# A change to a kernel

A Trainium2 kernel in Tile for eight cores. Each change is traced through the code before it is run; then its result is given, and at the end why.

## The reference

~~~python
import numpy as np
import jax
import jax.numpy as jnp
def _softmax(x, axis=-1):
    return jax.nn.softmax(x, axis=axis)
def _gelu(x):
    return jax.nn.gelu(x, approximate=True)
def _silu(x):
    return jax.nn.silu(x)
def _sigmoid(x):
    return jax.nn.sigmoid(x)
def _layernorm(x, axis=-1, eps=1e-05):
    m = jnp.mean(x, axis=axis, keepdims=True)
    v = jnp.var(x, axis=axis, keepdims=True)
    return (x - m) / jnp.sqrt(v + eps)
def _scatter_add(tgt, idx, src, axis=0):
    return tgt.at[idx].add(src)
def _segment_sum(src, seg, n):
    return jax.ops.segment_sum(src, seg, n)
kernel_name = 'mk_seq_postln_d1_jaxref_r8_237d5a'
def setup_float32(seed: int=0):
    np.random.seed(seed)
    _w = jnp.asarray
    def _L0_attn_setup():
        import jax, jax.numpy as jnp
        import numpy as np
        NEG_INF = -1e+30
        def rotary_pos_emb(x):
            B, T, H, D = x.shape
            exponents = (jnp.arange(0, D, 2)[:D // 2] // D).astype(jnp.float32)
            freqs = 1.0 / jnp.power(jnp.float32(1000.0), exponents)
            theta = jnp.arange(T, dtype=jnp.float32)[:, None] * freqs[None, :]
            cos = jnp.cos(theta)[None, :, None, :]
            sin = jnp.sin(theta)[None, :, None, :]
            xr = x.astype(jnp.float32).reshape(B, T, H, D // 2, 2)
            x0, x1 = (xr[..., 0], xr[..., 1])
            out = jnp.stack([x0 * cos - x1 * sin, x0 * sin + x1 * cos], axis=-1)
            return out.reshape(B, T, H, D).astype(x.dtype)
        def attention_fwd(x, wq, wk, wv, wo, n_heads=32):
            B, T, C = x.shape
            hd = C // n_heads
            xq = (x @ wq.T).reshape(B, T, n_heads, hd)
            xk = (x @ wk.T).reshape(B, T, n_heads, hd)
            xv = (x @ wv.T).reshape(B, T, n_heads, hd)
            xq = rotary_pos_emb(xq)
            xk = rotary_pos_emb(xk)
            scale = hd ** (-0.5)
            scores = jnp.einsum('bqhd,bkhd->bhqk', xq, xk) * scale
            causal = jnp.tril(jnp.ones((T, T), dtype=bool))
            scores = jnp.where(causal[None, None], scores, NEG_INF)
            probs = jax.nn.softmax(scores.astype(jnp.float32), axis=-1).astype(xq.dtype)
            out = jnp.einsum('bhqk,bkhd->bqhd', probs, xv).reshape(B, T, C)
            return out @ wo.T
        key = jax.random.key(0)
        ks = jax.random.split(key, 5)
        B, T, C = (2, 256, 512)
        s = 0.02
        return {'x': jax.random.normal(ks[0], (B, T, C), jnp.float32), 'wq': jax.random.normal(ks[1], (C, C), jnp.float32) * s, 'wk': jax.random.normal(ks[2], (C, C), jnp.float32) * s, 'wv': jax.random.normal(ks[3], (C, C), jnp.float32) * s, 'wo': jax.random.normal(ks[4], (C, C), jnp.float32) * s}
    _L0_attn_in = _L0_attn_setup()
    def _L0_ffn_setup():
        import jax, jax.numpy as jnp
        import numpy as np
        RMS_EPS = 1e-05
        key = jax.random.key(0)
        k1, k2, k3, k4 = jax.random.split(key, 4)
        B, S, H, I = (1, 256, 512, 1792)
        x = jax.random.normal(k1, (B, S, H), dtype=jnp.float32)
        ln_w = jnp.ones((H,), dtype=jnp.float32)
        gate_w = jax.random.normal(k2, (I, H), dtype=jnp.float32) * 0.02
        up_w = jax.random.normal(k3, (I, H), dtype=jnp.float32) * 0.02
        down_w = jax.random.normal(k4, (H, I), dtype=jnp.float32) * 0.02
        return {'x': x, 'ln_w': ln_w, 'gate_w': gate_w, 'up_w': up_w, 'down_w': down_w}
    _L0_ffn_in = _L0_ffn_setup()
    _d = {'L0_attn_x': _L0_attn_in['x'], 'L0_attn_wq': _L0_attn_in['wq'], 'L0_attn_wk': _L0_attn_in['wk'], 'L0_attn_wv': _L0_attn_in['wv'], 'L0_attn_wo': _L0_attn_in['wo'], 'L0_ffn_ln_w': _L0_ffn_in['ln_w'], 'L0_ffn_gate_w': _L0_ffn_in['gate_w'], 'L0_ffn_up_w': _L0_ffn_in['up_w'], 'L0_ffn_down_w': _L0_ffn_in['down_w']}
    _x0 = _d['L0_attn_x']
    _d['L0_attn_x'] = jax.random.normal(jax.random.fold_in(jax.random.key(0), 1), (2, 1024, 512), dtype=_x0.dtype)
    del _x0
    return _d
def reference_float32(L0_attn_x, L0_attn_wq, L0_attn_wk, L0_attn_wv, L0_attn_wo, L0_ffn_ln_w, L0_ffn_gate_w, L0_ffn_up_w, L0_ffn_down_w):
    def _L0_attn_ref(x, wq, wk, wv, wo):
        import jax, jax.numpy as jnp
        import numpy as np
        NEG_INF = -1e+30
        def rotary_pos_emb(x):
            B, T, H, D = x.shape
            exponents = (jnp.arange(0, D, 2)[:D // 2] // D).astype(jnp.float32)
            freqs = 1.0 / jnp.power(jnp.float32(1000.0), exponents)
            theta = jnp.arange(T, dtype=jnp.float32)[:, None] * freqs[None, :]
            cos = jnp.cos(theta)[None, :, None, :]
            sin = jnp.sin(theta)[None, :, None, :]
            xr = x.astype(jnp.float32).reshape(B, T, H, D // 2, 2)
            x0, x1 = (xr[..., 0], xr[..., 1])
            out = jnp.stack([x0 * cos - x1 * sin, x0 * sin + x1 * cos], axis=-1)
            return out.reshape(B, T, H, D).astype(x.dtype)
        def attention_fwd(x, wq, wk, wv, wo, n_heads=32):
            B, T, C = x.shape
            hd = C // n_heads
            xq = (x @ wq.T).reshape(B, T, n_heads, hd)
            xk = (x @ wk.T).reshape(B, T, n_heads, hd)
            xv = (x @ wv.T).reshape(B, T, n_heads, hd)
            xq = rotary_pos_emb(xq)
            xk = rotary_pos_emb(xk)
            scale = hd ** (-0.5)
            scores = jnp.einsum('bqhd,bkhd->bhqk', xq, xk) * scale
            causal = jnp.tril(jnp.ones((T, T), dtype=bool))
            scores = jnp.where(causal[None, None], scores, NEG_INF)
            probs = jax.nn.softmax(scores.astype(jnp.float32), axis=-1).astype(xq.dtype)
            out = jnp.einsum('bhqk,bkhd->bqhd', probs, xv).reshape(B, T, C)
            return out @ wo.T
        return attention_fwd(x, wq, wk, wv, wo)
    def _L0_ffn_ref(x, ln_w, gate_w, up_w, down_w):
        import jax, jax.numpy as jnp
        import numpy as np
        RMS_EPS = 1e-05
        var = jnp.mean(jnp.square(x), axis=-1, keepdims=True)
        nx = x * jax.lax.rsqrt(var + RMS_EPS) * ln_w
        g = jnp.einsum('bsh,ih->bsi', nx, gate_w)
        u = jnp.einsum('bsh,ih->bsi', nx, up_w)
        return jnp.einsum('bsi,hi->bsh', jax.nn.silu(g) * u, down_w)
    x = L0_attn_x
    x = _layernorm(x + _L0_attn_ref(x, L0_attn_wq, L0_attn_wk, L0_attn_wv, L0_attn_wo), axis=-1)
    x = _layernorm(x + _L0_ffn_ref(x, L0_ffn_ln_w, L0_ffn_gate_w, L0_ffn_up_w, L0_ffn_down_w), axis=-1)
    return x
_drawn_inputs = setup_float32
def setup_float32(seed=0):
    import zlib
    import numpy as np
    out = dict(_drawn_inputs(seed))
    spreads = {'L0_ffn_ln_w': (1.0, 0.2)}
    factors = {'L0_attn_wq': 8.0, 'L0_attn_wk': 8.0, 'L0_attn_wv': 3.126, 'L0_attn_wo': 3.157}
    for name, (base, spread) in spreads.items():
        noise = np.random.default_rng([zlib.crc32(name.encode()), seed]).standard_normal(out[name].shape)
        drawn = base * np.exp(spread * noise) if base else spread * noise
        out[name] = jnp.asarray(drawn.astype(out[name].dtype))
    for name, factor in factors.items():
        out[name] = (out[name] * factor).astype(out[name].dtype)
    return out
def setup_inputs():
    return {k: jnp.asarray(v).astype(jnp.bfloat16) for k, v in setup_float32(0).items()}
def reference(**inputs):
    out = reference_float32(**{k: v.astype(jnp.float32) for k, v in inputs.items()})
    return jax.tree.map(lambda v: v.astype(jnp.bfloat16), out)
~~~

## The kernel

This version passes the check below. Parts that the changes do not touch are left out, as marked.

~~~python
from contextlib import ExitStack
import numpy as np
import concourse.bass as bass
from concourse import mybir
BF = mybir.dt.bfloat16
F32 = mybir.dt.float32
I32 = mybir.dt.int32
AF = mybir.ActivationFunctionType
ALU = mybir.AluOpType
AX = mybir.AxisListType
GROUPS = [list(range(8))]
PSUM = bass.MemoryType.PSUM
EPS = 1e-5
NEG = -1e30
SHIFT = 64.0
FLOOR = 72.0
BOUND = 1.05
ROUNDS = ((0, 2), (1, 3))
NW = 256 + 3 * 896
VMASK = ()
KDMA = (1, 2, 3)
CHUNKS = (0, 2, 1, 3)
def input_shard_spec():
    hg = ("core_a", "core_b")
    return {
        "L0_attn_wq": (hg, None),
        "L0_attn_wk": (hg, None),
        "L0_attn_wv": (hg, None),
        "L0_attn_wo": (hg, "hbm"),
        "L0_ffn_ln_w": (hg,),
        "L0_ffn_gate_w": ("hbm", hg),
        "L0_ffn_up_w": ("hbm", hg),
        "L0_ffn_down_w": (hg, "hbm"),
    }
def _tables():
    t = np.arange(1024, dtype=np.float64)
    rows = np.stack([np.cos(t), np.sin(t), -np.sin(t)])
    return np.ascontiguousarray(rows.reshape(3, 8, 128).transpose(2, 0, 1).reshape(128, 24)).astype(np.float32)
class Step:
    def __init__(self, name, eng, dur, deps, fn, acq, rel, lat):
        self.name, self.eng, self.dur, self.deps, self.fn, self.acq, self.rel, self.lat = name, eng, dur, deps, fn, acq, rel, lat
class Plan:
    SYNC = 0.14
    def __init__(self, slots):
        self.slots = dict(slots)
        self.steps = {}
        self.uses = {}
        self.soft = []
        self.bonus = {}
    def add(self, name, eng, dur, deps=(), fn=None, acq=(), rel=(), lat=0.0):
        assert name not in self.steps, name
        eng = eng if isinstance(eng, dict) else {eng: dur}
        for d in deps:
            assert d in self.steps, (name, d)
        self.steps[name] = Step(name, eng, min(eng.values()), tuple(deps), fn, tuple(acq), tuple(rel), lat)
        for k in rel:
            self.uses[k] = self.uses.get(k, 0) + 1
# ... lines 58 to 67 left out
        before = {s.name: list(s.deps) for s in steps}
# ... lines 69 to 127 left out
def kernel(tc, ins, outs):
# ... lines 129 to 134 left out
    with ExitStack() as st:
        cst = st.enter_context(tc.tile_pool(name="cst", bufs=1))
        wk_pool = st.enter_context(tc.tile_pool(name="work", bufs=2))
        pp = st.enter_context(tc.tile_pool(name="probs", bufs=6))
        ps_sc = st.enter_context(tc.tile_pool(name="ps_sc", bufs=2, space=PSUM))
        ps_pv = st.enter_context(tc.tile_pool(name="ps_pv", bufs=1, space=PSUM))
        ps_mm = st.enter_context(tc.tile_pool(name="ps_mm", bufs=3, space=PSUM))
        warm = cst.tile([1, 2], F32, name="warm")
        nc.vector.memset(warm[:], 0.0)
        zer = cst.tile([128, 272], BF, name="zer")
# ... lines 145 to 148 left out
        xt_in = [cst.tile([128, 2, 512], BF, name=f"xin{c}") for c in range(4)]
        wqkv_n = cst.tile([128, 3, 512], BF, name="wqkv_n")
        for i, w in enumerate((wq, wk, wv)):
            nc.scalar.dma_start(out=wqkv_n[:, i, :], in_=w[:, :])
        tab = cst.tile([128, 3, 8], F32, name="tab")
# ... lines 154 to 160 left out
        lnw1 = cst.tile([128, 1], BF, name="lnw1")
        nc.sync.dma_start(out=lnw1[:], in_=lnw[:].rearrange("(p o) -> p o", o=1))
        wo_n = cst.tile([128, 256], BF, name="wo_n")
        nc.sync.dma_start(out=wo_n[:], in_=wo[:, :])
        gu_n = cst.tile([128, 2, 7, 128], BF, name="gu_n")
        nc.sync.dma_start(out=gu_n[:, 0], in_=gw[:, :].rearrange("(n p) c -> p n c", p=128))
        nc.sync.dma_start(out=gu_n[:, 1], in_=uw[:, :].rearrange("(n p) c -> p n c", p=128))
        d_n = cst.tile([128, 896], BF, name="d_n")
        nc.sync.dma_start(out=d_n[:], in_=dw[:, :])
        xres = []
        for r, chs in enumerate(ROUNDS):
            n = len(chs)
            t = cst.tile([64 * n, 512], BF, name=f"xres{r}")
            for b in range(2):
                for i, c in enumerate(chs):
                    o = (b * n + i) * 32
                    nc.sync.dma_start(out=t[o:o + 32, :], in_=x[b, bass.ds(pid * 32 + c * 256, 32), :])
            xres.append(t)
        ident = cst.tile([128, 128], BF, name="ident")
        nc.gpsimd.memset(ident[:], 1.0)
        nc.gpsimd.affine_select(ident[:], ident[:], pattern=[[1, 128]], compare_op=ALU.is_equal, fill=0.0, base=0, channel_multiplier=-1)
        aug = [cst.tile([128, 2, 2, 8, 32], BF, name=f"aug{i}") for i in range(4)]
        KT = cst.tile([128, 2, 4, 1024], BF, name="KT")
        nc.vector.memset(KT[:].rearrange("p a b c -> p (a b c)"), 0.0)
        V = cst.tile([128, 8, 8, 17], BF, name="V")
        def zero_aug(i):
            nc.gpsimd.memset(aug[i][:].rearrange("p a b h d -> p (a b h d)").bitcast(F32), 0.0)
            nc.gpsimd.memset(aug[i][:, :, 1, :, 16:17], 1.0)
        zero_aug(0)
        nc.gpsimd.memset(V[:, :, :, 16:17], 1.0)
        for i in range(1, 4):
            zero_aug(i)
        mskT = cst.tile([128, 2, 128], BF, name="mskT")
        nc.gpsimd.memset(mskT[:], 0.0)
        nc.gpsimd.affine_select(mskT[:], mskT[:], pattern=[[0, 2], [1, 128]], compare_op=ALU.is_ge, fill=NEG, base=0, channel_multiplier=-1)
        mskS = cst.tile([128, 2, 128], BF, name="mskS")
        nc.gpsimd.memset(mskS[:], 0.0)
        nc.gpsimd.affine_select(mskS[:], mskS[:], pattern=[[0, 2], [-1, 128]], compare_op=ALU.is_ge, fill=NEG, base=0, channel_multiplier=1)
        identf = cst.tile([128, 128], F32, name="identf")
        nc.gpsimd.tensor_copy(identf[:], ident[:])
        onesf = cst.tile([8, 128], F32, name="onesf")
        nc.gpsimd.memset(onesf[:], 1.0)
        wT = cst.tile([128, 4, 384], BF, name="wT")
        n2 = cst.tile([128, 8, 16], F32, name="n2")
        QTs = [cst.tile([128, 2, 256], BF, name=f"QT{c}") for c in range(4)]
        QAs = [cst.tile([128, 2, 256], BF, name=f"QA{c}") for c in range(2)]
        flag = cst.tile([1, 1], I32, name="flag")
        wsh = cst.tile([128, NW], BF, name="wsh")
        WT = cst.tile([128, 8, NW], BF, name="WT")
        lw = cst.tile([128, 1], F32, name="lw")
        T = {}
        plan = Plan({"mm": 3, "sc": 2, "pv": 1, "P": 6, "xT": 3, "sq": 4, "A": 3})
        add = plan.add
        def copy(e, o, i):
            (nc.scalar.copy if e == "ACT" else nc.vector.tensor_copy)(o, i)
        def ps_tile(tag, shape, dt, name):
            return {"mm": ps_mm, "sc": ps_sc, "pv": ps_pv}[tag].tile(shape, dt, tag=tag, name=name)
        for nm, t in (("w", 2.6), ("x0", 3.4), ("x1", 4.2), ("x2", 5.0), ("x3", 7.3), ("wo", 5.6), ("g", 6.8), ("u", 8.6), ("d", 9.3)):
            add("ld_" + nm, "DMA_" + nm, t)
        def f(e):
            T["w"] = ps = ps_tile("sc", [128, 4, 4, 128], BF, "ps_w")
            for i in range(3):
                for k in range(4):
                    nc.tensor.transpose(ps[:, i, k, :], wqkv_n[:, i, k * 128:(k + 1) * 128], ident[:])
        add("W", "PE", 1.3, ["ld_w"], f, acq=[("sc", "w")])
        for r in range(2):
            def f(e, r=r):
                copy(e, wT[:, :, r * 128:(r + 1) * 128].rearrange("p k (i m) -> p i k m", i=2),
                     T["w"][:, 0:2].rearrange("p i k (m r) -> p i k m r", r=2)[:, :, :, :, r])
            add(f"We{r}", {"ACT": 0.48, "DVE": 0.6}, 0, ["W"], f, rel=["w"])
        add("We2", {"ACT": 0.48, "DVE": 0.6}, 0, ["W"], lambda e: copy(e, wT[:, :, 256:384], T["w"][:, 2]), rel=["w"])
        for c in range(4):
            def f(e, c=c):
                T["x", c] = ps = ps_tile("mm", [128, 4, 256], BF, f"ps_x{c}")
                for k in range(4):
                    for j in range(2):
                        nc.tensor.transpose(ps[:, k, j * 128:(j + 1) * 128], xt_in[c][:, j, k * 128:(k + 1) * 128], ident[:])
                T["xT", c] = wk_pool.tile([128, 4, 256], BF, tag="xT", bufs=3, name=f"xT{c}")
# ... lines 239 to 243 left out
            for j in range(2):
                blk = 2 * c + j
                def f(e, c=c, j=j, blk=blk, tag=tag):
                    T["q", blk] = pq = ps_tile(tag, [128, 512], F32, f"ps_q{blk}")
                    for k in range(4):
                        nc.tensor.matmul(pq[:, 0:384], T["xT", c][:, k, j * 128:(j + 1) * 128], wT[:, k, :], start=(k == 0), stop=(k == 3))
                add(f"Q{blk}", "PE", 0.8, ["We0", "We1", "We2", f"xE{c}0", f"xE{c}1"], f, acq=[(tag, f"q{blk}")], rel=[f"xT{c}"])
                def f(e, blk=blk):
                    T["A", blk] = wk_pool.tile([128, 256], F32, tag="rotA", bufs=3, name=f"rotA{blk}")
                    nc.scalar.activation(T["A", blk][:], T["q", blk][:, 0:256], AF.Copy, scale=tab[:, 0, blk:blk + 1])
                add(f"A{blk}", "ACT", 0.36, [f"Q{blk}"], f, acq=[("A", f"A{blk}")])
                def f(e, c=c, j=j, blk=blk):
                    pq, A = T["q", blk], T["A", blk]
                    agv = aug[c][:, j].rearrange("p s h d -> p (s h) d")
                    nc.vector.scalar_tensor_tensor(
                        agv[:, :, 0:8], pq[:, 128:256].rearrange("p (m i) -> p m i", i=8), tab[:, 2, blk:blk + 1],
                        A[:, 0:128].rearrange("p (m i) -> p m i", i=8), op0=ALU.mult, op1=ALU.add)
                    nc.vector.scalar_tensor_tensor(
                        agv[:, :, 8:16], pq[:, 0:128].rearrange("p (m i) -> p m i", i=8), tab[:, 1, blk:blk + 1],
                        A[:, 128:256].rearrange("p (m i) -> p m i", i=8), op0=ALU.mult, op1=ALU.add)
                add(f"R{blk}", "DVE", 0.53, [f"A{blk}"], f, rel=[f"q{blk}", f"A{blk}"])
                add(f"V{blk}", {"ACT": 0.16, "DVE": 0.2}, 0, [f"Q{blk}"],
                    lambda e, blk=blk: copy(e, V[:, blk, :, 0:16], T["q", blk][:, 256:384].rearrange("p (h d) -> p h d", h=8)), rel=[f"q{blk}"])
                lo = 0 if c > 1 else 8
                def f(e, c=c, j=j, blk=blk, lo=lo):
                    agv = aug[c][:, j].rearrange("p s h d -> p (s h) d")
                    T["sq", blk] = sq = wk_pool.tile([128, 16, 16], F32, tag="sq", bufs=4, name=f"sq{blk}")
                    nc.gpsimd.tensor_mul(sq[:, lo:, :], agv[:, lo:, 0:16], agv[:, lo:, 0:16])
                add(f"S{blk}", "POOL", 0.4 if lo else 0.65, [f"R{blk}"], f, acq=[("sq", f"sq{blk}")])
                add(f"N{blk}", "DVE", 0.2 if lo else 0.34, [f"S{blk}"],
                    lambda e, blk=blk, lo=lo: nc.vector.tensor_reduce(n2[:, blk, lo:], T["sq", blk][:, lo:, :], axis=AX.X, op=ALU.add),
                    rel=[f"sq{blk}"])
            def f(e, c=c):
                T["k", c] = ps = ps_tile("mm", [128, 2, 256], BF, f"ps_kT{c}")
                for j in range(2):
                    for g in range(2):
                        nc.tensor.transpose(
                            ps[:, g, j * 128:(j + 1) * 128],
                            aug[c][:, j, 1, 4 * g:4 * g + 4, :].rearrange("p h d -> p (h d)"), ident[:])
            add(f"K{c}", "PE", 0.28, [f"R{2 * c}", f"R{2 * c + 1}"], f, acq=[("mm", f"k{c}")])
            if c in KDMA:
                ku = cst.tile([128, 2, 256], BF, name=f"ku{c}")
                add(f"Ku{c}", {"ACT": 0.48, "DVE": 0.33}, 0, [f"K{c}"], lambda e, c=c, ku=ku: copy(e, ku[:], T["k", c][:]), rel=[f"k{c}"])
            for h in range(4):
                if c in KDMA:
                    add(f"Ke{c}_{h}", "SP", 0.06, [f"Ku{c}"],
                        lambda e, c=c, h=h, ku=ku: nc.sync.dma_start(
# ... lines 291 to 294 left out
        def q_transpose(c, nm):
            ps = ps_tile("mm", [128, 2, 256], BF, f"ps_q{nm}{c}")
            for j in range(2):
                for g in range(2):
                    nc.tensor.transpose(
                        ps[:, g, j * 128:(j + 1) * 128],
                        aug[c][:, j, 0, 4 * g:4 * g + 4, :].rearrange("p h d -> p (h d)"), ident[:])
            return ps
        def add_q(c, nm, dst, deps):
            def f(e):
                T["q" + nm, c] = q_transpose(c, nm)
            add(f"Q{nm}{c}", "PE", 0.28, deps, f, acq=[("mm", f"q{nm}{c}")])
            add(f"Q{nm}e{c}", {"ACT": 0.48, "DVE": 0.33}, 0, [f"Q{nm}{c}"], lambda e: copy(e, dst[:], T["q" + nm, c][:]), rel=[f"q{nm}{c}"])
        def head_mm(o, lhsT, rhs, start):
            nc.tensor.matmul(o, lhsT, rhs, start=start, stop=True, skip_group_check=True)
        def k_ready(c):
            return [f"Ke{c}_{h}" for h in range(4)]
        def rowmax_units(c, j):
            nblk = 2 * c + j + 1
            for k0 in range(0, nblk, 4):
                W = 128 * min(4, nblk - k0)
                for gs in ([(0, 1)] if W <= 256 else [(0,), (1,)]):
                    for p in range(2):
                        yield k0, W, 128 * k0 + W == 128 * nblk, gs, p
        def rowmax_mm(sc, QT, j, k0, W, diag, gs, p):
            n = len(gs)
            v = sc[:, :, 0:n * W].rearrange("p e (g w) -> p e g w", g=n)
            if diag:
                for e in range(2):
                    nc.tensor.matmul(v[:, e, :, W - 128:W], ident[:], mskS[:, 0:n, :], start=True, stop=True, skip_group_check=True)
            for i, g in enumerate(gs):
                for e in range(2):
                    head_mm(v[:, e, i, :], QT[:, g, j * 128:(j + 1) * 128], KT[:, g, 2 * p + e, k0 * 128:k0 * 128 + W], not diag)
            return v
        def rowmax_reduce(mx, v, gs, p):
            nc.vector.tensor_reduce(
                mx[:, gs[0]:gs[0] + len(gs), 2 * p:2 * p + 2].rearrange("p g e -> p e g"), v, axis=AX.X, op=ALU.max)
        def lower(c, j, mx):
            nc.vector.tensor_tensor(
                aug[c][:, j, 0, :, 16], aug[c][:, j, 0, :, 16], mx.rearrange("p g h -> p (g h)"), op=ALU.subtract)
        for c in range(2):
            add_q(c, "a", QAs[c], [f"R{2 * c}", f"R{2 * c + 1}"])
            for j in range(2):
                mx = cst.tile([128, 2, 4], F32, name=f"mx{c}{j}")
                names = []
                for u, unit in enumerate(rowmax_units(c, j)):
                    nm = f"m{c}{j}{u}"
                    def f(e, c=c, j=j, unit=unit, nm=nm):
                        T[nm] = rowmax_mm(ps_tile("sc", [128, 2, 512], F32, nm), QAs[c], j, *unit)
                    cols = len(unit[3]) * unit[1] * 2
                    add("M" + nm, "PE", 0.13 * (1 + unit[2]) + cols / 1950 - 0.1, [f"Qae{c}"] + [n for i in range(c + 1) for n in k_ready(i)], f, acq=[("sc", nm)])
                    add("X" + nm, "DVE", 0.07 + cols / 960, ["M" + nm],
                        lambda e, nm=nm, mx=mx, unit=unit: rowmax_reduce(mx, T[nm], *unit[3:]), rel=[nm])
                    names.append("X" + nm)
                add(f"L{c}{j}", "DVE", 0.08, names, lambda e, c=c, j=j, mx=mx: lower(c, j, mx))
            add_q(c, "b", QTs[c], [f"L{c}0", f"L{c}1"])
        def small(name, shape, dt=F32):
            return cst.tile(shape, dt, name=name)
        kh, km, kd, nq, sd = small("kh", [128, 8]), small("km", [8, 1]), small("kd", [8, 8]), small("nq", [128, 4, 8]), small("sd", [128, 4, 8], I32)
        smx, mn, m1 = small("smx", [128, 2, 2, 8]), small("mn", [128, 1]), small("m1", [1, 1])
        add("B0", "DVE", 0.14, [f"N{b}" for b in range(8)],
            lambda e: nc.vector.tensor_reduce(kh[:], n2[:, :, 8:16].rearrange("p b h -> p h b"), axis=AX.X, op=ALU.max))
        def f(e):
            T["pk"] = ps_tile("mm", [8, 128], F32, "ps_k")
            nc.tensor.transpose(T["pk"][:], kh[:], identf[:])
        add("B1", "PE", 0.2, ["B0"], f, acq=[("mm", "pk")])
        def f(e):
            nc.vector.reduce_max(km[:], T["pk"][:], axis=AX.X)
            nc.vector.tensor_scalar(kd[:], identf[0:8, 0:8], km[:], None, op0=ALU.mult)
        add("B2", "DVE", 0.45, ["B1"], f, rel=["pk"])
        def f(e):
            T["pb"] = ps_tile("mm", [128, 8], F32, "ps_kb")
            nc.tensor.matmul(T["pb"][:], onesf[:], kd[:], start=True, stop=True)
        add("B3", "PE", 0.15, ["B2"], f, acq=[("mm", "pb")])
        def f(e):
            nc.vector.tensor_tensor(nq[:], n2[:, 4:8, 0:8], T["pb"][:].unsqueeze(1).to_broadcast([128, 4, 8]), op=ALU.mult)
            nc.vector.tensor_scalar(sd[:], nq[:].bitcast(I32), 0.5, float(0x1FBD1DF5), op0=ALU.mult, op1=ALU.add)
            for c in (2, 3):
                nc.vector.tensor_scalar(
                    aug[c][:, :, 0, :, 16], sd[:, 2 * c - 4:2 * c - 2, :].bitcast(F32), -BOUND, 4.0 * SHIFT, op0=ALU.mult, op1=ALU.add)
        add("B4", "DVE", 0.6, ["B3"], f, rel=["pb"])
        for c in (2, 3):
            add_q(c, "b", QTs[c], ["B4"])
        for p in range(2):
            def f(e, p=p):
                T["ps", p] = ps = ps_tile("sc", [128, 2, 512], F32, f"ps_s{p}")
                for o in range(8):
                    QT, j, g = QTs[2 + o // 4], o // 2 % 2, o % 2
                    for i in range(2):
                        head_mm(ps[:, i, o * 32:o * 32 + 32], QT[:, g, j * 128:(j + 1) * 128], KT[:, g, 2 * p + i, 0:32], True)
            add(f"B5{p}", "PE", 0.42, ["Qbe2", "Qbe3"] + k_ready(0), f, acq=[("sc", f"ps{p}")])
            add(f"B6{p}", "DVE", 0.6, [f"B5{p}"],
                lambda e, p=p: nc.vector.tensor_reduce(
                    smx[:, p], T["ps", p][:, :, 0:256].rearrange("p e (a k) -> p e a k", k=32), axis=AX.X, op=ALU.max),
                rel=[f"ps{p}"])
        add("B7", "DVE", 0.1, ["B60", "B61"],
            lambda e: nc.vector.tensor_reduce(mn[:], smx[:].rearrange("p a e b -> p (a e b)"), axis=AX.X, op=ALU.min))
        def f(e):
            T["pm"] = ps_tile("mm", [1, 128], F32, "ps_m")
            nc.tensor.transpose(T["pm"][:], mn[:], identf[:])
        add("B8", "PE", 0.15, ["B7"], f, acq=[("mm", "pm")])
        def f(e):
            nc.vector.tensor_reduce(m1[:], T["pm"][:], axis=AX.X, op=ALU.min)
            nc.vector.tensor_scalar(flag[:], m1[:], -4.0 * FLOOR, None, op0=ALU.is_lt)
        add("B9", "DVE", 0.4, ["B8"], f, rel=["pm"])
        ENG = mybir.EngineType
        def f(e):
            need = nc.values_load(flag[:], engines=[ENG.PE, ENG.DVE], min_val=0, max_val=1)
            with tc.If(need > 0):
                sc = ps_tile("sc", [128, 2, 512], F32, "sc_if")
                mxs = cst_if.tile([128, 2, 2, 4], F32, name="mx_if")
                for c in (2, 3):
                    for j in range(2):
                        for unit in rowmax_units(c, j):
                            rowmax_reduce(mxs[:, min(unit[0], 1)], rowmax_mm(sc, QTs[c], j, *unit), *unit[3:])
                        nc.vector.tensor_max(mxs[:, 0], mxs[:, 0], mxs[:, 1])
                        lower(c, j, mxs[:, 0])
                    nc.vector.tensor_copy(QTs[c][:], q_transpose(c, "f")[:])
        cst_if = cst
        add("IFv", "DVE", 1.5, ["B9"], None)
        add("IF", "PE", 1.7, ["B9"], f, acq=[("sc", "if"), ("mm", "if2")], rel=["if", "if2"])
        add("IFe", "DVE", 0.3, ["IF", "IFv"], None)
        def woT(k):
            return WT[:, :, 0:256].rearrange("p (n h) (a c) -> p h a n c", h=2, a=2)[:, k // 2, k % 2]
        def guT(s, k, i):
            o = 256 + s * 896 + (i % 7) * 128
            return WT[:, 2 * k + i // 7, o:o + 128]
        def dT(i):
            o = 2048 + (i % 7) * 128
            return WT[:].rearrange("p (n h) f -> p h n f", h=2)[:, i // 7, :, o:o + 128]
        add("lw", "POOL", 0.1, ["ld_wo"], lambda e: nc.gpsimd.tensor_copy(lw[:], lnw1[:]))
        def add_w(nm, n, src, o, scale, dep):
            def f(e):
                T["w" + nm] = ps = ps_tile("mm", [128, n * 128], BF, "ps_w" + nm)
                for i in range(n):
                    nc.tensor.transpose(ps[:, i * 128:(i + 1) * 128], src(i), ident[:])
            add("w" + nm, "PE", 0.07 * n, [dep], f, acq=[("mm", "w" + nm)])
            def f(e):
                if e == "ACT":
                    nc.scalar.activation(wsh[:, o:o + n * 128], T["w" + nm][:], AF.Copy, scale=scale)
                else:
                    nc.vector.tensor_scalar(wsh[:, o:o + n * 128], T["w" + nm][:], scale, None, op0=ALU.mult)
            add("we" + nm, {"ACT": 0.06 + n * 0.108, "DVE": 0.06 + n * 0.08}, 0, ["w" + nm, "lw"], f, rel=["w" + nm])
# ... lines 438 to 441 left out
        send = [cst.tile([128, 8, len(cs), 32], BF, name=f"send{r}") for r, cs in enumerate(ROUNDS)]
        recv = [cst.tile([128, 8, len(cs), 32], BF, name=f"recv{r}") for r, cs in enumerate(ROUNDS)]
        osb = [cst.tile([64 * len(cs), 512], BF, name=f"osb{r}") for r, cs in enumerate(ROUNDS)]
        gath = [[cst.tile([64 * len(cs), 8, 256], BF, name=f"gath{r}{h}") for h in range(2)] for r, cs in enumerate(ROUNDS)]
        cc_box = []
        def exchange_weights(e):
            cc = cc_box[0]
            inc = cc.remote_dma_broadcast_einops(WT[:], wsh[:], remote_sem=cc.sems[2], repeat="R p f -> S p R f")
            cc.wait_inc(cc.sems[2], inc, acquire=[WT[:]])
        def exchange_in(r):
            cc = cc_box[0]
            inc = cc.remote_dma_broadcast_einops(
                recv[r][:].rearrange("p s c t -> p s (c t)"), send[r][:].rearrange("p s c t -> p s (c t)"),
                remote_sem=cc.sems[r], rearrange="R p S t -> S p R t")
            cc.wait_inc(cc.sems[r], inc, acquire=[recv[r][:]])
        def exchange_out(r, h):
            cc = cc_box[0]
            sem = cc.sems[3 + 2 * r + h]
            inc = cc.remote_dma_broadcast_einops(gath[r][h][:], osb[r][:, h * 256:(h + 1) * 256], remote_sem=sem, repeat="R p f -> S p R f")
            cc.wait_inc(sem, inc, acquire=[gath[r][h][:]])
            n = len(ROUNDS[r])
            for b in range(2):
                for i, c in enumerate(ROUNDS[r]):
                    o = (b * n + i) * 32
                    nc.sync.dma_start(
                        out=out[b, c * 256:(c + 1) * 256, h * 256:(h + 1) * 256].rearrange("(s t) f -> t s f", t=32),
                        in_=gath[r][h][o:o + 32, :, :])
        add("wx", "POOL", 0.1, ["weo", "weg", "weu", "wed"], exchange_weights, lat=18.5)
        def scores(c, kp, g, ps):
            diag = kp == c
            scs = [ps_tile("sc", [128, 2, 512], F32, f"sc{c}_{kp}_{g}_{p}") for p in ps]
            if diag and c not in VMASK:
                for sc in scs:
                    for e in range(2):
                        nc.tensor.matmul(
                            sc[:, e, :].rearrange("p (a b) -> p a b", a=2)[:, :, 0:128], ident[:], mskT[:],
                            start=True, stop=True, skip_group_check=True)
            for i in range(2):
                kb = 2 * kp + i
                q0 = 128 if (diag and i == 1) else 0
                for p, sc in zip(ps, scs):
                    for e in range(2):
                        head_mm(sc[:, e, i * 256:i * 256 + 256 - q0], KT[:, g, 2 * p + e, kb * 128:kb * 128 + 128], QTs[c][:, g, q0:256], not diag or c in VMASK)
            return scs
        def add_attention(c):
            gate = [f"Qbe{c}"] + (["IF", "IFe"] if c > 1 else [])
            last = None
            exps = T.setdefault("exps", [])
            for kp in [c] + list(range(c)):
                diag = kp == c
                W = 384 if diag else 512
                for g in range(2):
                    for ps in [(0,), (1,)]:
                        nm = f"{c}{kp}{g}{ps[0]}"
                        def f(e, kp=kp, g=g, ps=ps):
                            for p, sc in zip(ps, scores(c, kp, g, ps)):
                                T["s", c, kp, g, p] = sc
                        prev = [T["last_s"]] if "last_s" in T else []
                        T["last_s"] = "s" + nm
                        add("s" + nm, "PE", 0.4 if diag and c in VMASK else 0.66 if diag else 0.53, gate + prev + k_ready(kp) + k_ready(c), f,
                            acq=[("sc", f"s{c}{kp}{g}{p}") for p in ps])
                        for p in ps:
                            key = f"{c}{kp}{g}{p}"
                            def f(e, kp=kp, g=g, p=p, W=W):
                                T["P", c, kp, g, p] = P = pp.tile([128, 2, 512], BF, tag="P", name=f"P{c}_{kp}_{g}_{p}")
                                nc.scalar.activation(P[:, :, 0:W], T["s", c, kp, g, p][:, :, 0:W], AF.Exp, scale=0.25)
                            if exps:
                                plan.soft.append((exps[-1], "e" + key))
                            exps.append("e" + key)
                            src = "s" + nm
                            if diag and c in VMASK:
                                def mk(e, kp=kp, g=g, p=p):
                                    v = T["s", c, kp, g, p][:].rearrange("p e (a b) -> p e a b", a=2)[:, :, :, 0:128]
                                    nc.vector.tensor_tensor(v, v, mskT[:].unsqueeze(1).to_broadcast([128, 2, 2, 128]), op=ALU.add)
                                src = "k" + key
                                add(src, "DVE", 0.6, ["s" + nm], mk)
                            add("e" + key, "ACT", 0.05 + 2 * W / 1200, [src], f, acq=[("P", "P" + key)], rel=["s" + key])
                            def f(e, kp=kp, g=g, p=p, diag=diag):
                                P, pv = T["P", c, kp, g, p], T["pv", c]
                                for i in range(2):
                                    for h in range(2):
                                        hd = 4 * g + 2 * p + h
                                        for q in range(2):
                                            if diag and i == 1 and q == 0:
                                                continue
                                            col = i * 256 + (0 if (diag and i == 1) else q * 128)
                                            nc.tensor.matmul(
                                                pv[:, q, hd, :], P[:, h, col:col + 128], V[:, 2 * kp + i, hd, :],
                                                start=False, stop=True, skip_group_check=True)
                            if last is None:
                                def z(e):
                                    T["pv", c] = pv = ps_tile("pv", [128, 2, 8, 17], F32, f"pv{c}")
                                    nc.tensor.matmul(pv[:].rearrange("p a b d -> p (a b d)"), zer[:, 0:128], zer[:], start=True, stop=True, skip_group_check=True)
                                add(f"z{c}", "PE", 0.14, gate, z, acq=[("pv", f"pv{c}")])
                                last = []
                            add("v" + key, "PE", 0.15 if diag else 0.19, ["e" + key, f"z{c}", f"V{2 * kp}", f"V{2 * kp + 1}"], f, rel=["P" + key])
                            last.append("v" + key)
            r = [c in cs for cs in ROUNDS].index(True)
            O = cst.tile([128, 2, 8, 16], BF, name=f"O{c}")
            rec = cst.tile([128, 2, 8], F32, name=f"rec{c}")
            def f(e):
                pv = T["pv", c]
                nc.vector.reciprocal(rec[:], pv[:, :, :, 16])
                nc.vector.tensor_tensor(O[:], pv[:, :, :, 0:16], rec[:].unsqueeze(3).to_broadcast([128, 2, 8, 16]), op=ALU.mult)
            add(f"f{c}", "DVE", 0.65, last, f, rel=[f"pv{c}"])
            def f(e):
                T["o", c] = po = ps_tile("mm", [128, 8, 32], BF, f"ps_o{c}")
                for q in range(2):
                    nc.tensor.transpose(po[:, 4 * q:4 * q + 4, :].rearrange("p s t -> p (s t)"), O[:, q].rearrange("p h d -> p (h d)"), ident[:])
            add(f"ft{c}", "PE", 0.14, [f"f{c}"], f, acq=[("mm", f"o{c}")])
            add(f"fe{c}", {"ACT": 0.27, "DVE": 0.2}, 0, [f"ft{c}"],
                lambda e: copy(e, send[r][:, :, ROUNDS[r].index(c), :], T["o", c][:]), rel=[f"o{c}"])
        def stats(ps, T, n, nm):
            sts = wk_pool.tile([128, 6], F32, tag="st" + nm[:1], name="st" + nm)
            nc.vector.bn_stats(sts[0:T], ps)
            mv = wk_pool.tile([128, 2], F32, tag="mv" + nm[:1], name="mv" + nm)
            nc.vector.bn_aggr(mv[0:T], sts[0:T])
            w = wk_pool.tile([128, 4, n], F32, tag="ve" + nm[:1], name="ve" + nm)[0:T]
# ... lines 560 to 569 left out
        def add_ffn(r):
# ... lines 571 to 573 left out
            W = {}
            add(f"xi{r}", "POOL", 0.1, [f"fe{c}" for c in ROUNDS[r]], lambda e: exchange_in(r), lat=1.7)
            def f(e):
                W["y"] = py = ps_tile("mm", [128, 512], F32, f"ps_y{r}")
                nc.tensor.matmul(py[0:Tn], ident[0:Tn, 0:Tn], xres[r][:], start=True, stop=False)
                for k in range(4):
                    nc.tensor.matmul(py[0:Tn], recv[r][:, 2 * k:2 * k + 2].rearrange("p b c t -> p (b c t)"), woT(k), start=False, stop=(k == 3))
            add(f"y{r}", "PE", 1.35, [f"xi{r}", "wx"], f, acq=[("mm", f"y{r}")])
            def f(e):
                W["r"], W["m"] = stats(W["y"][0:Tn], Tn, 2, f"a{r}")
            add(f"sa{r}", "DVE", 2.52, [f"y{r}"], f)
            nx = cst.tile([Tn, 512], BF, name=f"nx{r}")
            x1 = cst.tile([Tn, 512], BF, name=f"x1{r}")
            nb = cst.tile([Tn, 2], F32, name=f"nb{r}")
# ... lines 588 to 595 left out
            def f(e):
                W["t"] = pt = ps_tile("mm", [128, 4, Tn], BF, f"ps_nx{r}")
                for k in range(4):
                    nc.tensor.transpose(pt[:, k, :], nx[:, k * 128:(k + 1) * 128], ident[0:Tn, 0:Tn])
            add(f"nt{r}", "PE", 0.25, [f"nxa{r}", f"nxb{r}"], f, acq=[("mm", f"nt{r}")])
            nxT = cst.tile([128, 4, Tn], BF, name=f"nxT{r}")
            add(f"ne{r}", {"ACT": 0.06 + Tn / 300, "DVE": 0.07 + Tn / 480}, 0, [f"nt{r}"], lambda e: copy(e, nxT[:], W["t"][:]), rel=[f"nt{r}"])
            aT = cst.tile([128, 14, Tn], BF, name=f"aT{r}")
# ... lines 604 to 606 left out
            for i0 in range(0, 14, step):
# ... lines 608 to 610 left out
                    def f(e, s=s, nm=nm, i0=i0, m=m):
                        W[nm, i0] = pg = ps_tile("mm", [128, step, Tn], F32, f"ps_{nm}{r}{i0}")
                        for i in range(m):
                            for k in range(4):
                                nc.tensor.matmul(pg[:, i, :], guT(s, k, i0 + i), nxT[:, k, :], start=(k == 0), stop=(k == 3))
                    add(nm + k_, "PE", mmt * 4 * m, [f"ne{r}", "wx"] + ([f"g{k_}"] if s else []), f, acq=[("mm", nm + k_)])
                def f(e, i0=i0, m=m):
                    W["th", i0] = th = wk_pool.tile([128, step, Tn], F32, tag="th", bufs=3, name=f"th{r}{i0}")
                    nc.scalar.activation(th[:, 0:m], W["g", i0][:, 0:m], AF.Tanh, scale=0.5)
                add("th" + k_, "ACT", 0.05 + m * Tn / 1200, ["g" + k_], f)
                def f(e, i0=i0, m=m):
                    th = W["th", i0]
                    nc.vector.scalar_tensor_tensor(th[:, 0:m], th[:, 0:m], 1.0, W["g", i0][:, 0:m], op0=ALU.add, op1=ALU.mult)
# ... lines 624 to 628 left out
                def f(e, gi=gi, i0=i0, m=m):
                    if gi == 0:
                        W["y2"] = ps_tile("mm", [128, 512], F32, f"ps_y2{r}")
                        nc.tensor.matmul(W["y2"][0:Tn], ident[0:Tn, 0:Tn], x1[:], start=True, stop=False)
                    for i in range(i0, i0 + m):
                        nc.tensor.matmul(W["y2"][0:Tn], aT[:, i, :], dT(i), start=False, stop=(i == 13))
                deps = ["au" + k_, f"x1{r}", "u" + groups[-1][2]] + ([f"d{r}_{gi - 1}"] if gi else [])
                add(f"d{r}_{gi}", "PE", 0.265 * (m + (gi == 0)), deps, f, acq=[("mm", f"y2{r}")] if gi == 0 else [])
            def f(e):
                W["r2"], W["m2"] = stats(W["y2"][0:Tn], Tn, 1, f"b{r}")
                nc.vector.tensor_scalar(nb[:, 1:2], W["r2"], W["m2"], -1.0, op0=ALU.mult, op1=ALU.mult)
# ... lines 640 to 650 left out
        with tc.collective(replica_groups=GROUPS, shared_outs=[t[:] for t in recv + gath[0] + gath[1] + [WT]], sems=7) as cc:
            cc_box.append(cc)
            order = plan.order()
            with tc.manual_schedule(engines={ENG.PE, ENG.Activation, ENG.DVE, ENG.Pool}):
                dm = ps_pv.tile([128, 272], F32, tag="pv", name="dummy")
# ... lines 656 to 661 left out
~~~

## The check

Each version is built for the chip and then run in the instruction-level simulator with its race detector on. The run must end, and the outputs must be finite and agree with the reference within bounds. A version can fail by a data race, a semaphore race, a deadlock, NaN or inf, wrong values, a read of memory that it has not written, or a refusal by the build. The simulator fills memory that was never written with NaN and refuses most reads of bytes that still belong to an earlier tile. Tile gives a tile its slot at its first write; tiles of one tag take their slots in the order in which the code first writes them, while other ready work may be reordered; a deadlock over slots is found when the kernel is built.

## Change 1, to the kernel above

~~~diff
--- before.py
+++ after.py
@@ -17,8 +17,9 @@
 BOUND = 1.05
 ROUNDS = ((0, 2), (1, 3))
 NW = 256 + 3 * 896
-VMASK = ()
-KDMA = (1, 2, 3)
+PMASK = (1, 2, 3)
+KDMA = ()
+PM_ENG = {"POOL": 1.0, "DVE": 0.4}
 CHUNKS = (0, 2, 1, 3)
 def input_shard_spec():
     hg = ("core_a", "core_b")
@@ -193,6 +194,9 @@
         mskT = cst.tile([128, 2, 128], BF, name="mskT")
         nc.gpsimd.memset(mskT[:], 0.0)
         nc.gpsimd.affine_select(mskT[:], mskT[:], pattern=[[0, 2], [1, 128]], compare_op=ALU.is_ge, fill=NEG, base=0, channel_multiplier=-1)
+        mskP = cst.tile([128, 2, 128], BF, name="mskP")
+        nc.gpsimd.memset(mskP[:], 3e38)
+        nc.gpsimd.affine_select(mskP[:], mskP[:], pattern=[[0, 2], [1, 128]], compare_op=ALU.is_ge, fill=0.0, base=0, channel_multiplier=-1)
         mskS = cst.tile([128, 2, 128], BF, name="mskS")
         nc.gpsimd.memset(mskS[:], 0.0)
         nc.gpsimd.affine_select(mskS[:], mskS[:], pattern=[[0, 2], [-1, 128]], compare_op=ALU.is_ge, fill=NEG, base=0, channel_multiplier=1)
@@ -203,7 +207,7 @@
         wT = cst.tile([128, 4, 384], BF, name="wT")
         n2 = cst.tile([128, 8, 16], F32, name="n2")
         QTs = [cst.tile([128, 2, 256], BF, name=f"QT{c}") for c in range(4)]
-        QAs = [cst.tile([128, 2, 256], BF, name=f"QA{c}") for c in range(2)]
+        QAs = [cst.tile([128, 2, 256], BF, name="QA0")]
         flag = cst.tile([1, 1], I32, name="flag")
         wsh = cst.tile([128, NW], BF, name="wsh")
         WT = cst.tile([128, 8, NW], BF, name="WT")
@@ -264,7 +268,7 @@
                 add(f"R{blk}", "DVE", 0.53, [f"A{blk}"], f, rel=[f"q{blk}", f"A{blk}"])
                 add(f"V{blk}", {"ACT": 0.16, "DVE": 0.2}, 0, [f"Q{blk}"],
                     lambda e, blk=blk: copy(e, V[:, blk, :, 0:16], T["q", blk][:, 256:384].rearrange("p (h d) -> p h d", h=8)), rel=[f"q{blk}"])
-                lo = 0 if c > 1 else 8
+                lo = 0 if c > 0 else 8
                 def f(e, c=c, j=j, blk=blk, lo=lo):
                     agv = aug[c][:, j].rearrange("p s h d -> p (s h) d")
                     T["sq", blk] = sq = wk_pool.tile([128, 16, 16], F32, tag="sq", bufs=4, name=f"sq{blk}")
@@ -332,7 +336,7 @@
         def lower(c, j, mx):
             nc.vector.tensor_tensor(
                 aug[c][:, j, 0, :, 16], aug[c][:, j, 0, :, 16], mx.rearrange("p g h -> p (g h)"), op=ALU.subtract)
-        for c in range(2):
+        for c in range(1):
             add_q(c, "a", QAs[c], [f"R{2 * c}", f"R{2 * c + 1}"])
             for j in range(2):
                 mx = cst.tile([128, 2, 4], F32, name=f"mx{c}{j}")
@@ -350,8 +354,8 @@
             add_q(c, "b", QTs[c], [f"L{c}0", f"L{c}1"])
         def small(name, shape, dt=F32):
             return cst.tile(shape, dt, name=name)
-        kh, km, kd, nq, sd = small("kh", [128, 8]), small("km", [8, 1]), small("kd", [8, 8]), small("nq", [128, 4, 8]), small("sd", [128, 4, 8], I32)
-        smx, mn, m1 = small("smx", [128, 2, 2, 8]), small("mn", [128, 1]), small("m1", [1, 1])
+        kh, km, kd, nq, sd = small("kh", [128, 8]), small("km", [8, 1]), small("kd", [8, 8]), small("nq", [128, 6, 8]), small("sd", [128, 6, 8], I32)
+        smx, mn, m1 = small("smx", [128, 2, 2, 12]), small("mn", [128, 1]), small("m1", [1, 1])
         add("B0", "DVE", 0.14, [f"N{b}" for b in range(8)],
             lambda e: nc.vector.tensor_reduce(kh[:], n2[:, :, 8:16].rearrange("p b h -> p h b"), axis=AX.X, op=ALU.max))
         def f(e):
@@ -367,25 +371,25 @@
             nc.tensor.matmul(T["pb"][:], onesf[:], kd[:], start=True, stop=True)
         add("B3", "PE", 0.15, ["B2"], f, acq=[("mm", "pb")])
         def f(e):
-            nc.vector.tensor_tensor(nq[:], n2[:, 4:8, 0:8], T["pb"][:].unsqueeze(1).to_broadcast([128, 4, 8]), op=ALU.mult)
+            nc.vector.tensor_tensor(nq[:], n2[:, 2:8, 0:8], T["pb"][:].unsqueeze(1).to_broadcast([128, 6, 8]), op=ALU.mult)
             nc.vector.tensor_scalar(sd[:], nq[:].bitcast(I32), 0.5, float(0x1FBD1DF5), op0=ALU.mult, op1=ALU.add)
-            for c in (2, 3):
+            for c in (1, 2, 3):
                 nc.vector.tensor_scalar(
-                    aug[c][:, :, 0, :, 16], sd[:, 2 * c - 4:2 * c - 2, :].bitcast(F32), -BOUND, 4.0 * SHIFT, op0=ALU.mult, op1=ALU.add)
-        add("B4", "DVE", 0.6, ["B3"], f, rel=["pb"])
-        for c in (2, 3):
+                    aug[c][:, :, 0, :, 16], sd[:, 2 * c - 2:2 * c, :].bitcast(F32), -BOUND, 4.0 * SHIFT, op0=ALU.mult, op1=ALU.add)
+        add("B4", "DVE", 0.7, ["B3"], f, rel=["pb"])
+        for c in (1, 2, 3):
             add_q(c, "b", QTs[c], ["B4"])
         for p in range(2):
             def f(e, p=p):
                 T["ps", p] = ps = ps_tile("sc", [128, 2, 512], F32, f"ps_s{p}")
-                for o in range(8):
-                    QT, j, g = QTs[2 + o // 4], o // 2 % 2, o % 2
+                for o in range(12):
+                    QT, j, g = QTs[1 + o // 4], o // 2 % 2, o % 2
                     for i in range(2):
                         head_mm(ps[:, i, o * 32:o * 32 + 32], QT[:, g, j * 128:(j + 1) * 128], KT[:, g, 2 * p + i, 0:32], True)
-            add(f"B5{p}", "PE", 0.42, ["Qbe2", "Qbe3"] + k_ready(0), f, acq=[("sc", f"ps{p}")])
-            add(f"B6{p}", "DVE", 0.6, [f"B5{p}"],
+            add(f"B5{p}", "PE", 0.63, ["Qbe1", "Qbe2", "Qbe3"] + k_ready(0), f, acq=[("sc", f"ps{p}")])
+            add(f"B6{p}", "DVE", 0.87, [f"B5{p}"],
                 lambda e, p=p: nc.vector.tensor_reduce(
-                    smx[:, p], T["ps", p][:, :, 0:256].rearrange("p e (a k) -> p e a k", k=32), axis=AX.X, op=ALU.max),
+                    smx[:, p], T["ps", p][:, :, 0:384].rearrange("p e (a k) -> p e a k", k=32), axis=AX.X, op=ALU.max),
                 rel=[f"ps{p}"])
         add("B7", "DVE", 0.1, ["B60", "B61"],
             lambda e: nc.vector.tensor_reduce(mn[:], smx[:].rearrange("p a e b -> p (a e b)"), axis=AX.X, op=ALU.min))
@@ -403,11 +407,12 @@
             with tc.If(need > 0):
                 sc = ps_tile("sc", [128, 2, 512], F32, "sc_if")
                 mxs = cst_if.tile([128, 2, 2, 4], F32, name="mx_if")
-                for c in (2, 3):
+                for c in (1, 2, 3):
                     for j in range(2):
                         for unit in rowmax_units(c, j):
                             rowmax_reduce(mxs[:, min(unit[0], 1)], rowmax_mm(sc, QTs[c], j, *unit), *unit[3:])
-                        nc.vector.tensor_max(mxs[:, 0], mxs[:, 0], mxs[:, 1])
+                        if c > 1:
+                            nc.vector.tensor_max(mxs[:, 0], mxs[:, 0], mxs[:, 1])
                         lower(c, j, mxs[:, 0])
                     nc.vector.tensor_copy(QTs[c][:], q_transpose(c, "f")[:])
         cst_if = cst
@@ -460,17 +465,18 @@
             inc = cc.remote_dma_broadcast_einops(gath[r][h][:], osb[r][:, h * 256:(h + 1) * 256], remote_sem=sem, repeat="R p f -> S p R f")
             cc.wait_inc(sem, inc, acquire=[gath[r][h][:]])
             n = len(ROUNDS[r])
-            for b in range(2):
-                for i, c in enumerate(ROUNDS[r]):
+            for i, c in enumerate(ROUNDS[r]):
+                for b in range(2):
+                    q = nc.scalar if r == len(ROUNDS) - 1 and b else nc.sync
                     o = (b * n + i) * 32
-                    nc.sync.dma_start(
+                    q.dma_start(
                         out=out[b, c * 256:(c + 1) * 256, h * 256:(h + 1) * 256].rearrange("(s t) f -> t s f", t=32),
                         in_=gath[r][h][o:o + 32, :, :])
         add("wx", "POOL", 0.1, ["weo", "weg", "weu", "wed"], exchange_weights, lat=18.5)
         def scores(c, kp, g, ps):
             diag = kp == c
             scs = [ps_tile("sc", [128, 2, 512], F32, f"sc{c}_{kp}_{g}_{p}") for p in ps]
-            if diag and c not in VMASK:
+            if diag and c not in PMASK:
                 for sc in scs:
                     for e in range(2):
                         nc.tensor.matmul(
@@ -481,10 +487,10 @@
                 q0 = 128 if (diag and i == 1) else 0
                 for p, sc in zip(ps, scs):
                     for e in range(2):
-                        head_mm(sc[:, e, i * 256:i * 256 + 256 - q0], KT[:, g, 2 * p + e, kb * 128:kb * 128 + 128], QTs[c][:, g, q0:256], not diag or c in VMASK)
+                        head_mm(sc[:, e, i * 256:i * 256 + 256 - q0], KT[:, g, 2 * p + e, kb * 128:kb * 128 + 128], QTs[c][:, g, q0:256], not diag or c in PMASK)
             return scs
         def add_attention(c):
-            gate = [f"Qbe{c}"] + (["IF", "IFe"] if c > 1 else [])
+            gate = [f"Qbe{c}"] + (["IF", "IFe"] if c > 0 else [])
             last = None
             exps = T.setdefault("exps", [])
             for kp in [c] + list(range(c)):
@@ -498,7 +504,7 @@
                                 T["s", c, kp, g, p] = sc
                         prev = [T["last_s"]] if "last_s" in T else []
                         T["last_s"] = "s" + nm
-                        add("s" + nm, "PE", 0.4 if diag and c in VMASK else 0.66 if diag else 0.53, gate + prev + k_ready(kp) + k_ready(c), f,
+                        add("s" + nm, "PE", 0.4 if diag and c in PMASK else 0.66 if diag else 0.53, gate + prev + k_ready(kp) + k_ready(c), f,
                             acq=[("sc", f"s{c}{kp}{g}{p}") for p in ps])
                         for p in ps:
                             key = f"{c}{kp}{g}{p}"
@@ -508,14 +514,17 @@
                             if exps:
                                 plan.soft.append((exps[-1], "e" + key))
                             exps.append("e" + key)
-                            src = "s" + nm
-                            if diag and c in VMASK:
+                            add("e" + key, "ACT", 0.05 + 2 * W / 1200, ["s" + nm], f, acq=[("P", "P" + key)], rel=["s" + key])
+                            src = "e" + key
+                            if diag and c in PMASK:
                                 def mk(e, kp=kp, g=g, p=p):
-                                    v = T["s", c, kp, g, p][:].rearrange("p e (a b) -> p e a b", a=2)[:, :, :, 0:128]
-                                    nc.vector.tensor_tensor(v, v, mskT[:].unsqueeze(1).to_broadcast([128, 2, 2, 128]), op=ALU.add)
+                                    v = T["P", c, kp, g, p][:].rearrange("p e (a b) -> p e a b", a=2)[:, :, :, 0:128]
+                                    if e == "DVE":
+                                        nc.vector.tensor_tensor(v, v, mskP[:].unsqueeze(1).to_broadcast([128, 2, 2, 128]), op=ALU.min)
+                                    else:
+                                        nc.gpsimd.affine_select(v, v, pattern=[[0, 2], [0, 2], [1, 128]], compare_op=ALU.is_ge, fill=0.0, base=0, channel_multiplier=-1)
                                 src = "k" + key
-                                add(src, "DVE", 0.6, ["s" + nm], mk)
-                            add("e" + key, "ACT", 0.05 + 2 * W / 1200, [src], f, acq=[("P", "P" + key)], rel=["s" + key])
+                                add(src, PM_ENG, 0, ["e" + key], mk)
                             def f(e, kp=kp, g=g, p=p, diag=diag):
                                 P, pv = T["P", c, kp, g, p], T["pv", c]
                                 for i in range(2):
@@ -534,7 +543,7 @@
                                     nc.tensor.matmul(pv[:].rearrange("p a b d -> p (a b d)"), zer[:, 0:128], zer[:], start=True, stop=True, skip_group_check=True)
                                 add(f"z{c}", "PE", 0.14, gate, z, acq=[("pv", f"pv{c}")])
                                 last = []
-                            add("v" + key, "PE", 0.15 if diag else 0.19, ["e" + key, f"z{c}", f"V{2 * kp}", f"V{2 * kp + 1}"], f, rel=["P" + key])
+                            add("v" + key, "PE", 0.15 if diag else 0.19, [src, f"z{c}", f"V{2 * kp}", f"V{2 * kp + 1}"], f, rel=["P" + key])
                             last.append("v" + key)
             r = [c in cs for cs in ROUNDS].index(True)
             O = cst.tile([128, 2, 8, 16], BF, name=f"O{c}")
~~~

### Trace

1. Hunks in order.
- Constants: `VMASK` goes, `PMASK = (1, 2, 3)` comes, `KDMA = ()`, and `PM_ENG` allows POOL or DVE.
- New SBUF tile `mskP` [128,2,128] BF.
- `QAs` shrinks to one tile.
- `lo = 0 if c > 0`: sq and n2 now cover q for blocks 2..7.
- The exact row-max loop is `range(1)`.
- `nq`, `sd` grow to six blocks and `smx` to 12.
- B4 covers c=1,2,3, and so does `add_q`.
- B5 fills 12 columns groups of 32; B6 reads 0:384.
- The If covers c=1,2,3, with a guarded `tensor_max`.
- Output DMAs are partly on `nc.scalar`.
- `scores` uses PMASK, and the gate includes IF for c>0.
- Masking moves from the scores to P after the exp, and v waits on `src`.

2. Names. Is any reader left of `VMASK`, `QAs[1]`, or the mx tiles of c=1? Every printed use of `VMASK` is replaced. `QAs[c]` is indexed only in `for c in range(1)`. `QTs[1]` previously came from L10/L11 and is now produced by `add_q(c, "b", QTs[c], ["B4"])`. Each step name Qb1, Qbe1 is added once, because the first loop stops at c=0. The dictionary keys therefore do not collide in `assert name not in self.steps`.

3. `KDMA = ()`. For every c the Ku step is skipped, and each h takes the other branch, which is partly left out. Chunk 0 took that branch already, and it must define `Ke0_h` because `k_ready(0)` needs it. Whether its text is right for c=1..3 cannot be read here. Its columns of KT are c-dependent, and nothing printed ties it to c=0. `ku` is defined only in the first branch, where its lambda also sits.

4. Norms. Does `n2[:, 2:8, 0:8]` have a writer for each block? For blk 2, c=1, lo=0: S2 writes sq[:, 0:, :], 16 rows, reading `agv[:, 0:, 0:16]`, which R2 wrote as 0:8 and 8:16. N2 writes n2[:, 2, 0:16]. Blk 5 and blk 7 do the same. Blocks 0 and 1 write only 8:16, and their 0:8 half stays unwritten; B0 reads only 8:16, and `nq` begins at block 2. B0 waits on all N steps and B4 comes after it, so the unwritten corner is never touched.

5. B4 indices. c=1 gives sd[:, 0:2], c=2 gives 2:4, c=3 gives 4:6, inside [128,6,8]. `T["pb"]` broadcasts to [128,6,8]; it is the only PSUM operand of the multiply. `aug[1][:, :, 0, :, 16]` had zero from `zero_aug(1)` and is now assigned the bound. Qb1 waits on B4, so QTs[1] carries the column, and K has 1.0 in column 16.

6. B5. o=0..3 takes QTs[1], o=4..7 QTs[2], o=8..11 QTs[3]. The last column group is 352:384 of 512, in bank i. Each matmul has start True and nothing accumulates later, so clearing the bank's bits loses no data, as the Trainium skill's PSUM page states that first_mm clears bits only. B6 reads 384/32 = 12 groups, and `smx[:, p]` is [128,2,12], all written before B7. Deps now include Qbe1. Keys 0..31 are visible to every query from 256 up, so the test is meaningful for chunk 1.

7. If body. c=1, j=0: nblk=3, one k0=0, W=384, gs (0,) then (1,), p 0 and 1: four units that fill mxs[:, 0] completely. j=1: W=512, the same. mxs[:, 1] is not written on c=1; could it be read as NaN? `if c > 1` skips the max. c=2, j=0: k0=0 W=512 and k0=4 W=128 write both halves. The diagonal flag for c=1, j=0 is 384 == 384, so the mask matmul opens the bank and head_mm with start False adds there and overwrites elsewhere.

8. Slots in the If. `q_transpose` now makes three mm tiles against one reserved entry `("mm", "if2")`. Can the third starve? Each is read by `tensor_copy` in the same trip, and nothing keeps a handle, so likely not. The block uses one more mm tile than before, with no holder outside the block. The planner's own code is left out, so its model cannot be checked.

9. Mask geometry. For a diagonal, P holds i=0 at 0:256 (queries 0..255) and i=1 at 256:384 (queries 128..255). The triangles are 0:128 and 256:384. `(a b)` with a=2 gives b=256, and `[..., 0:128]` selects exactly 0:128 and 256:384. The exp wrote 0:384, so columns 384:512 stay outside both the mask and v. The condition is q - p >= 0 with p the key, the same sense as `mskT`. Both variants zero the entries with key > query.

10. Legality of both variants. DVE: bf16 P and mskP broadcast to [128,2,2,128], both in SBUF from partition 0, so there is no quadrant mismatch. 3e38 lies below bf16's maximum. GPSIMD: P is SBUF, pattern has three free dims matching v, in place like the other selects. POOL touches no PSUM here, where the old mask's operand was PSUM.

11. Can an unmasked future score overflow? On the bound path kh covers all eight blocks, future keys too, so scores stay near 4·64 and exp(64) is about 6e27. After the If, the visible row max is 0, and only a future key can exceed it. Chunk 1 rows see at least 257 keys. With q·k spread near 90 for a large query, an excess near 150 gives exp(37). Even an infinity would be turned to 0 by min(inf, 0) or by the select. Row 0 style cases, with few visible keys, belong to chunk 0, which keeps the additive mask. The bf16 rounding of column 16 is common to all keys of a query and cancels in the normalisation.

12. k reads and writes P after e; v has dep `src`, which is k for the diagonals of the chunks in `PMASK` and e otherwise. Between ACT, POOL or DVE and PE, Tile tracks the same tile P, so semaphores follow. The P slot is released by v only. `rel=["s"+key]` still goes with e, so the score bank frees after the exp. v's old dep on e is implied through k.

13. Engine queues. POOL also carries xi, wx and the outputs. Mask steps come before f, ft, fe and then xi of the same round; a wait for the weights sitting ahead of them needs only the other cores' sends, which need no mask. No cycle shows. The gate adds IF for c=1, and IF depends on B9, which needs nothing of the attention.

14. Output DMAs. With r=1 and b=1 the store is issued on ACT. Both queues are HWDGE, plain bf16 copies to disjoint b, so the lack of order between them is harmless. Each reads gath after `wait_inc` acquires it. For half h=0, ACT might stand on a remote arrival before producing h=1. The remote sends of h=0 precede the peers' own ACT stores, so no circular wait forms from the printed lines. The call sites are left out.

15. Space. Three ku tiles and one QA go, 4096 B per partition, against mskP's 512 B and 192 B more for `nq`, `sd` and `smx`. The total falls.

16. Weighing. No fault is met. The riskiest new access is the in-place rewrite of P between exp and v, closed by `[src, f"z{c}", ...]`; next is mxs[:, 1] at c=1, closed by `if c > 1`. Leftover doubt lies in the hidden Ke branch, the planner and the scalar-queue stores. The forecast is that the version passes.

Verdict before the run: it passes the check (chance of passing: 82 in 100).

### Result

The version produced NaN or inf.

~~~text
concourse.bass_interp.WorkerFailure: Worker process crashed during simulation: 5 (exit code 1), 7 (exit code 1)
Worker 5 raised bass_rust.NonfiniteError: dt.float32@sc1_1_0_0_1052_set:[[1024, 128], [512, 2], [1, 384]]_acted has 2 nonfinite elements, 0.002034505208333333%
(The other workers' errors are in this exception's `raised`, and on stderr.)
~~~

## Trying a fix

Worker 5 reports 2 nonfinite values among the 128 x 2 x 384 results of `AF.Exp` on `sc1_1_0_0`; worker 7's text is not printed. With `PMASK` holding 1, future keys reach the exp unmasked. The bound keeps exponents near 64, so overflow points to the If: `rowmax_mm` masks future keys, `lower` puts the largest visible score at 0, and a future key about 355 above it (355 x 0.25 = 88.7) overflows fp32. Masking P afterwards is too late. Step 11 estimated an excess of 150 and trusted `min` with infinity. A repair must supply headroom before the exp while visible sums stay normal. Adding `4.0 * SHIFT` to the If's maxima does so for chunks 1, 2 and 3 and keeps the post-exp mask; the constant cancels in normalisation.

~~~diff
--- before.py
+++ after.py
@@ -414,4 +414,5 @@
                         if c > 1:
                             nc.vector.tensor_max(mxs[:, 0], mxs[:, 0], mxs[:, 1])
+                        nc.vector.tensor_scalar(mxs[:, 0], mxs[:, 0], 4.0 * SHIFT, None, op0=ALU.add)
                         lower(c, j, mxs[:, 0])
                     nc.vector.tensor_copy(QTs[c][:], q_transpose(c, "f")[:])
~~~

In the If path the best visible exponent is now near -64, so a future key needs an excess near 152 instead of 88 to overflow. The denominator stays near 1.6e-28 or above, its reciprocal is finite, and only terms below about e^-23 of the largest approach underflow. The larger column 16 rounds coarser in bf16, but equally for all keys of a query. The remaining risk is an excess beyond 152, or a fault outside the If. Chance of passing: 80 in 100.

The patched version produced NaN or inf.

~~~text
concourse.bass_interp.WorkerFailure: Worker process crashed during simulation: 7 (exit code 1)
Worker 7 raised bass_rust.NonfiniteError: dt.float32@sc1_1_0_0_1058_set:[[1024, 128], [512, 2], [1, 384]]_acted has 1 nonfinite elements, 0.0010172526041666665%
~~~

### A second try, on top of the first

The first patch fell short. Only worker 7 is now named, with 1 nonfinite value in `sc1_1_0_0`; whether worker 5 is cured or was cut off is not shown. The mechanism stays: on a diagonal of chunk 1 future keys enter `AF.Exp` unmasked. After the If the visible maximum is near -64, so an excess over 152 still overflows. Likely a few chunk 1 queries are outliers: `L0_attn_x` comes from `fold_in(key, 1)` and `wq` from `ks[1]`, which may give the same draws, so one q component of a token below 512 could reach 0.16 x 512 = 82. No constant then covers every future key while visible sums stay normal. Chunk 1 needs its mask before the exp; `PMASK` without 1 restores the `mskT` matmul there. Chunks 2 and 3 hold later tokens and keep the new mask.

~~~diff
--- before.py
+++ after.py
@@ -18,5 +18,5 @@
 ROUNDS = ((0, 2), (1, 3))
 NW = 256 + 3 * 896
-PMASK = (1, 2, 3)
+PMASK = (2, 3)
 KDMA = ()
 PM_ENG = {"POOL": 1.0, "DVE": 0.4}
~~~

Chunk 1's diagonal scores now receive -1e30 before the exp, as chunk 0's do, so no future key there can overflow, whatever its size. The matmul flags follow `PMASK` in both places, and v falls back to its e step. Chunks 2 and 3 keep post-exp masking, with 64 of headroom from the first patch and at least 513 visible keys. The risk is an overflow on chunk 3, or a later fault not yet reached. Chance of passing: 82 in 100.

The patched version passed the check.

The run confirms that with `mskT` back before chunk 1's exp no checked value is nonfinite (the patched version was not run on a chip). The patch cures the inf and gives up post-exp masking for chunk 1. Whether the first patch's added line is still needed for chunks 2 and 3, and the guess about shared draws, stay untested. "Chunk 1 needs its mask before the exp" is too strong: capping its scores there would also keep the exp finite. So is the first try's "A repair must supply headroom before the exp", since a mask before the exp is a repair as well. Its "The bound keeps exponents near 64" should read at most about 64, because the bound is a ceiling.

## Why change 1 failed

The deciding rule comes from the check: an inf in an activation's result fails, even where it is later discarded. Before the change, `scores` opened chunk 1's diagonal with the `mskT` matmul, so a future key's exp was 0 whatever its score. That these cores took the If is inferred, not printed.

By the code, `min` of inf with 0, or `affine_select` with `fill=0.0`, leaves 0 before `v` reads P (chip run: not run). On a chip no harm follows from this inf, and only the checker objects.

The trace in hindsight. Step 11 went wrong. It raised the right question, then closed it with "q·k spread near 90" and "an excess near 150 gives exp(37)". Neither number comes from the printed code. Nothing there bounds the excess of a future key over the visible maximum so tightly, and `setup_float32` multiplies wq and wk by 8.0 each, which makes the products of q and k 64 times as large. The flag is raised only when some row's maximum over the first 32 keys lies below `-4.0 * FLOOR` = -288, far below the bound's ceiling of 256. The If is therefore entered only where the products of query and key norms are large and wide score spreads are possible.

The same step's "Even an infinity would be turned to 0" is right about the value written but does not answer the check. Step 9 confirmed the mask's geometry and step 12 its place after the exp, without carrying that order back to the range of the exp. Step 16 then ranked other accesses as riskier and left the exp out.

The first try made a similar estimate: it lowered the shift by a constant without a bound on the excess, and a nonfinite value remained. The patched version masks chunk 1 before the exp, which needs no such bound there; chunks 2 and 3 still rest on the size of the excess.

To carry over. When a causal mask moves from before the exp to after it, bound the masked scores too, on every path that sets the shift. A shift taken from visible keys alone does not bound them, a constant headroom helps only as far as the excess is known, and a check for nonfinite intermediates fails even if the mask later writes 0.
